# A change to a kernel

A Trainium2 kernel in Tile. Each change is traced through the code before it is run; then its result is given, and at the end why.

## The inputs

From the reference program:

~~~python
kernel_name = 'mk_adj_preln_d4_adj_64_76e23d'
~~~

The reference program's inputs, by name, type and shape:

~~~text
x: float32 [16, 1024, 64]
adj: float32 [16, 1024, 1024]
nodemask: bool [16, 1024]
L0_gnn_t: float32 []
L0_gnn_W1: float32 [128, 64]
L0_gnn_b1: float32 [64]
L0_gnn_W2: float32 [64, 64]
L0_gnn_b2: float32 [64]
L0_gnn_E1: float32 [128, 64]
L0_gnn_be1: float32 [64]
L0_gnn_E2: float32 [64, 1]
L0_gnn_be2: float32 [1]
L2_gnn_W1: float32 [64, 128]
L2_gnn_b1: float32 [128]
L2_gnn_W2: float32 [128, 64]
L2_gnn_b2: float32 [64]
L3_gnn_W_neighbors: float32 [64, 64]
L3_gnn_W_self: float32 [64, 64]
L3_gnn_bias: float32 [1, 64]
~~~

## The kernel

This version passes the check below. Parts that the changes do not touch are left out, as marked.

~~~python
from contextlib import ExitStack
import concourse.bass as bass
import concourse.tile as tile
from concourse import mybir
from concourse._compat import with_exitstack
F32 = mybir.dt.float32
F16 = mybir.dt.float16
BF = mybir.dt.bfloat16
I32 = mybir.dt.int32
U16 = mybir.dt.uint16
U8 = mybir.dt.uint8
AF = mybir.ActivationFunctionType
ALU = mybir.AluOpType
AX = mybir.AxisListType
P = 128
C = 64
NB = 8
N = 1024
G = 32
L = 32
NCG = 16
NK = 6
NP = 4
T_THRESH = 10.0
F_ID, F_SW, F_ROW, F_LIDX, F_SGN, F_S2, F_RK, F_END = 0, 128, 380, 385, 386, 387, 403, 915
B_SW, B_SW2, B_LB, B_END = 0, 252, 504, 3576
H_ID, H_OFF, H_ONE, H_G, H_PI, H_END = 0, 128, 256, 384, 516, 1028
I16 = mybir.dt.int16
GROUPS = [(0, 1, 38, 17), (1, 1, 20, 15), (2, 2, 18, 12), (4, 2, 16, 10), (6, 2, 13, 1)]
E_ID, E_ONE, E_CAP, E_LOW, E_CN, E_Q, E_END = 0, 128, 256, 264, 272, 280, 320
J_ID, J_BIG, J_OFF, J_ST, J_ROW, J_ONE, J_PI, J_NI, J_END = 0, 128, 256, 384, 896, 1920, 2048, 2176, 2184
PLACES = [22, 20, 18, 17, 16, 14, 13, 12]
PACKS = [(22, 2, 64), (24, 4, 32), (28, 10, 12)]
KB = 4
def _span(cap, low):
    return (low - 1) // 4, -(-3 * (cap - 1) // 4)
def _network(cap, low):
    n = 1
    while n < cap:
# ... lines 40 to 60 left out
def _patterns(items):
# ... lines 62 to 66 left out
            def run(start, v):
                row = [start]
                while (z := (*x[:2], row[-1][2] + v[0], row[-1][3] + v[1])) in left:
                    row.append(z)
                return row
# ... lines 72 to 85 left out
    return out
def _program(cap, low):
    home, out = [0] * cap, []
    for layer in _network(cap, low):
        for greater in (True, False):
            items = [(home[i], home[j], i, j) for i, j, a, b in layer if (a if greater else b)]
            out += [(greater, p) for p in _patterns(items)]
        for i, j, _, _ in layer:
            home[i] ^= 1
            home[j] ^= 1
    lo, hi = _span(cap, low)
    return out, _patterns([(home[q], 0, q, q - lo) for q in range(lo, hi + 1)])
QT = sum((_span(cap, low)[1] + 1 - _span(cap, low)[0]) * n for _, n, cap, low in GROUPS)
@with_exitstack
def general_path(ctx: ExitStack, tc: tile.TileContext, t: dict, out: bass.AP):
    nc = tc.nc
    x_in, adj, nodemask = t["x"], t["adj"], t["nodemask"]
    B = x_in.shape[0]
    const = ctx.enter_context(tc.tile_pool(name="const", bufs=1))
    loads = ctx.enter_context(tc.tile_pool(name="loads", bufs=3))
    graph = ctx.enter_context(tc.tile_pool(name="graph", bufs=1))
    nodes = ctx.enter_context(tc.tile_pool(name="nodes", bufs=2))
    srt = ctx.enter_context(tc.tile_pool(name="srt", bufs=2))
    wpool = ctx.enter_context(tc.tile_pool(name="wpool", bufs=2))
    work = ctx.enter_context(tc.tile_pool(name="work", bufs=2))
    rows = ctx.enter_context(tc.tile_pool(name="rows", bufs=1))
    psum = ctx.enter_context(tc.tile_pool(name="psum", bufs=1, space=bass.MemoryType.PSUM))
    dram = ctx.enter_context(tc.tile_pool(name="dram", bufs=2, space=bass.MemoryType.DRAM))
    def bank(dt=F32):
        return psum.tile([P, 2048 // mybir.dt.size(dt)], dt, tag="t", name="pt", bufs=2)
    def big(shape, dt):
        return work.tile(shape, dt, tag="big", name="big", bufs=4)
    def mid(shape, dt):
        return work.tile(shape, dt, tag="mid", name="mid", bufs=4)
    cf = const.tile([P, F_END], F32, name="cf")
    nc.sync.dma_start(cf, t["cf"])
    cb = const.tile([P, B_END], BF, name="cb")
    nc.scalar.dma_start(cb, t["cb"])
    ch = const.tile([P, H_END], F16, name="ch")
    nc.scalar.dma_start(ch, t["ch"])
    identf, identh = cf[:, F_ID:F_ID + P], ch[:, H_ID:H_ID + P]
# ... lines 127 to 133 left out
    def swin(table, o):
        return table[:, 124 - o:252 - o]
    sw_f, sw_b, sw_b256 = cf[:, F_SW:F_SW + 252], cb[:, B_SW:B_SW + 252], cb[:, B_SW2:B_SW2 + 252]
    eps = const.tile([P, 1], F32, name="eps")
    nc.vector.memset(eps, 1e-5)
    def weight(name, n):
        w = const.tile([n, t[name].shape[1]], F32, name=name)
        nc.gpsimd.dma_start(w, t[name])
        return w
    def column(name, n):
        w = const.tile([n, 1], F32, name=name)
        nc.gpsimd.dma_start(w, t[name].rearrange("(n o) -> n o", o=1))
        return w
    def along(name, src):
        w = const.tile([P, C], F32, name=name)
        nc.gpsimd.dma_start(w, bass.AP(tensor=src.tensor, offset=src.offset, ap=[[0, P], [1, C]]))
        return w[:, None, :].to_broadcast([P, NB, C])
    w01, w02 = weight("L0_gnn_W1", 2 * C), weight("L0_gnn_W2", C)
    b01, b02 = column("L0_gnn_b1", C), along("b02", t["L0_gnn_b2"])
    w21, w22 = weight("L2_gnn_W1", C), weight("L2_gnn_W2", P)
    b21, b22 = column("L2_gnn_b1", P), along("b22", t["L2_gnn_b2"])
    w3n, w3s = weight("L3_gnn_W_neighbors", C), weight("L3_gnn_W_self", C)
    b3 = along("b3", t["L3_gnn_bias"])
    mask8 = const.tile([B * NB, P], U8, name="mask8")
    nc.gpsimd.dma_start(mask8, nodemask.rearrange("b (i p) -> (b i) p", p=P))
    maskf = const.tile([B * NB, P], F32, name="maskf")
# ... lines 160 to 162 left out
    mask = const.tile([P, B, NB], F32, name="mask")
    nc.vector.tensor_copy(mask.rearrange("p b i -> p (b i)"), pm[:, :B * NB])
    def preln(x):
        ha = nodes.tile([P, NB, C + 1], F32, name="ha")
        s = nodes.tile([P, 4, NB], F32, name="stat")
        xc = mid([P, NB, C], F32)
        sq = mid([P, NB, C], F32)
        nc.vector.tensor_reduce(s[:, 0], x, AX.X, ALU.add)
        nc.vector.tensor_scalar(s[:, 1], s[:, 0], 1.0 / C, None, op0=ALU.mult)
        nc.vector.tensor_tensor(xc, x, s[:, 1, :, None].to_broadcast([P, NB, C]), ALU.subtract)
        nc.scalar.activation(sq, xc, AF.Square)
        nc.vector.tensor_reduce(s[:, 2], sq, AX.X, ALU.add)
        nc.scalar.activation(s[:, 3], s[:, 2], AF.Sqrt, bias=eps, scale=1.0 / C)
        nc.vector.reciprocal(s[:, 2], s[:, 3])
        nc.vector.tensor_tensor(xc, xc, s[:, 2, :, None].to_broadcast([P, NB, C]), ALU.mult)
        nc.vector.tensor_scalar(ha[:, :, :C], xc, 0.0, None, op0=ALU.max)
        nc.gpsimd.memset(ha[:, :, C:], 1.0)
        return ha
    def transposed(h, dst):
        for q in range(2):
            p = bank()
            for u in range(4):
                nc.tensor.transpose(p[:C, u * P:(u + 1) * P], h[:, 4 * q + u, :C], identf)
            nc.scalar.copy(dst[:, q * 512:(q + 1) * 512], p[:C, :])
    def messages(h, adjt, dst, p0):
        for q in range(2):
            p = bank()
            for j in range(NB):
                nc.tensor.matmul(p[p0:p0 + C, :], h[:, j, :C], adjt[:, j, q * 512:(q + 1) * 512],
                                 start=j == 0, stop=j == NB - 1)
            nc.scalar.copy(dst[:, q * 512:(q + 1) * 512], p[p0:p0 + C, :])
    def per_node(p, lhs, w):
        for i in range(NB):
            nc.tensor.matmul(p[:, i * C:(i + 1) * C], lhs[:, i * P:(i + 1) * P], w, start=True, stop=True)
        return p.rearrange("p (i c) -> p i c", c=C)
    def load_graph(b):
        adjt = graph.tile([P, NB, N], F32, name="adjt")
        validt = graph.tile([P, NB, N], F16, name="validt")
        rems = [work.tile([P, NB // 2, N], U8, tag="cd", name="rem") for _ in range(2)]
        for i in range(NB):
            a = loads.tile([P, N], F32, name="a")
# ... lines 204 to 218 left out
            si = nodes.tile([P, 2], I32, name="si")
            nc.vector.tensor_scalar(si[:, 0:1], cum[:, N - 1:N], 1.0, None, op0=ALU.add)
            nc.vector.tensor_scalar(si[:, 1:2], si[:, 0:1], 1, None, op0=ALU.arith_shift_right)
            sf = nodes.tile([P, 4], F32, name="sf")
# ... lines 223 to 241 left out
        deg = graph.tile([P, 3, NB], F32, name="deg")
# ... lines 243 to 248 left out
        return adjt, validt, deg[:, 2]
    def layer0(x, adjt):
        ha = preln(x)
        zt = big([P, N], F32)
        transposed(ha, zt[:C])
        messages(ha, adjt, zt[C:], C)
        th = big([C, N], F32)
# ... lines 256 to 259 left out
        dh = per_node(bank(), th, w02)
        nc.vector.tensor_tensor(x, x, b02, ALU.add)
        nc.vector.tensor_tensor(x, x, dh, ALU.add)
    def layer1(x, adjt):
        ha = preln(x)
        den = nodes.tile([P, NB], F32, name="den")
# ... lines 266 to 285 left out
    def network(key, pay):
        def exchange(a, b, lo, hi, pa, pb, plo, phi, shape):
# ... lines 288 to 292 left out
            m = srt.tile([P, 512], F16, name="sm", bufs=1)
            d = srt.tile([P, 512], F16, name="sd", bufs=1)
# ... lines 295 to 303 left out
        def fresh():
            return (srt.tile([P, 512], F32, name="sk"),
                    None if pay is None else srt.tile([P, 512], F16, name="sp"))
        def step(size, mirror):
            nonlocal key, pay
            h = size // 2
            k2, p2 = fresh()
            def halves(v):
                if v is None:
                    return None, None
                v = v.rearrange("p (u v) -> p u v", v=size)
                return v[:, :, :h], (v[:, :, size - 1:h - 1:-1] if mirror else v[:, :, h:])
            (a, b), (lo, hi), (pa, pb), (plo, phi) = map(halves, (key, k2, pay, p2))
            exchange(a, b, lo, hi, pa, pb, plo, phi, (512 // size, h))
            key, pay = k2, p2
# ... lines 319 to 343 left out
    def rank_nodes(ha):
        key = srt.tile([P, 512], F32, name="sk")
# ... lines 346 to 360 left out
        scratch = dram.tile([G, C, L], F32, name="scratch")
# ... lines 362 to 364 left out
        split = srt.tile([P, 3, NCG, L], BF, name="split", bufs=1)
# ... lines 366 to 369 left out
        key = srt.tile([P, 512], F32, name="sk")
# ... lines 371 to 385 left out
        buk = srt.tile([P, NB, NCG, 4], F16, name="buk", bufs=1)
        bits = srt.tile([P, NP, NB, NCG, 4], F16, name="bits", bufs=1)
# ... lines 388 to 398 left out
    def positions(validt):
        kb = rows.tile([P, NK, N], F16, name="kb")
        kr = rows.tile([P, 512], F16, name="kr")
        coef = rows.tile([P, 512], F32, name="coef")
# ... lines 403 to 422 left out
    def bucket_weights(cg, buk, bits):
        bk = buk[:, :, cg, None, :]
        oh = wpool.tile([P, NB, G + 1, 4], BF, name="oh")
        nc.vector.tensor_tensor(oh, bk.to_broadcast([P, NB, G + 1, 4]),
                                iota_g[:, None].to_broadcast([P, NB, G + 1, 4]), ALU.is_equal)
        below = wpool.tile([P, NB, G, 4], BF, name="below")
        nc.vector.tensor_tensor(below, bk.to_broadcast([P, NB, G, 4]),
                                iota_g[:, None, 1:].to_broadcast([P, NB, G, 4]), ALU.is_lt)
        edge = wpool.tile([P, NB, G, 4], BF, name="edge", bufs=1)
        nc.vector.tensor_tensor(edge, oh[:, :, 1:], oh[:, :, :G], ALU.subtract)
        pieces = [wpool.tile([P, NB, G, 4], BF, name="piece", bufs=5) for _ in range(NP)]
# ... lines 434 to 438 left out
    def ts(o, a, s0, op0, s1=None, op1=None):
        if op1 is None:
            nc.vector.tensor_scalar(o, a, s0, None, op0=op0)
        else:
            nc.vector.tensor_scalar(o, a, s0, s1, op0=op0, op1=op1)
    SHR, AND = ALU.logical_shift_right, ALU.bitwise_and
    def bit_counts(w):
        c1, c2, c4, u = (rows.tile([P, 512], U16, name=n) for n in ("c1", "c2", "c4", "tmp"))
        tt = nc.vector.tensor_tensor
        ts(u, w, 1, SHR, 0x5555, AND)
        tt(c1, w, u, ALU.subtract)
        ts(u, c1, 2, SHR, 0x3333, AND)
        ts(c2, c1, 0x3333, AND)
        tt(c2, c2, u, ALU.add)
        ts(u, c2, 4, SHR)
        tt(c4, c2, u, ALU.add)
        ts(c4, c4, 0x0F0F, AND)
        return c1, c2, c4, u
    def select_bit(w0, w1, r):
        tt = nc.vector.tensor_tensor
        m, s, v = (rows.tile([P, 512], U16, name=n) for n in ("m", "s", "v"))
        def descend(n, first=False):
            tt(m, r, v, ALU.is_ge)
            tt(v, v, m, ALU.mult)
            tt(r, r, v, ALU.subtract)
            if first:
                ts(s, m, float(n), ALU.mult)
            else:
                ts(v, m, float(n), ALU.mult)
                tt(s, s, v, ALU.add)
# ... lines 469 to 475 left out
        top = rows.tile([P, 512], U16, name="top")
# ... lines 477 to 485 left out
        place = rows.tile([P, 512], BF, name="place", bufs=2)
        tt(place, s, top, ALU.add)
        return place
    def quantiles(ha, validt, split, buk, bits, kb, kr, coef):
        res = nodes.tile([P, NB, C], F32, name="res", bufs=1)
        for cgp in range(NCG // 2):
            acc = [psum.tile([P, 512], F32, name=n) for n in ("cu", "h0", "h1")]
            below_k = []
            for tl in range(4):
# ... lines 495 to 497 left out
                cd = work.tile([P, 2 + NP, 512], F16, name="cd")
                for i, w in enumerate(weights):
                    p = psum.tile([P, 512], F32, name="pg", bufs=2)
# ... lines 501 to 508 left out
                for k in range(NK):
                    pr = work.tile([P, 1 + NP, 512], BF, name="pr")
# ... lines 511 to 518 left out
            w0, w1, r = (rows.tile([P, 512], U16, name=n) for n in ("w0", "w1", "r"))
# ... lines 520 to 523 left out
            val = psum.tile([P, 512], F32, name="val")
            for tl in range(4):
                g, h = divmod(tl, 2)
                cg = 2 * cgp + g
                if h == 0:
                    tab = work.tile([P, 3, L, 4], BF, name="tab")
# ... lines 530 to 553 left out
            def part(v, h):
                v = v[:, 4 * h:4 * h + 4, :C].rearrange("p f (c g) -> p f g c", g=NCG)
                return v[:, :, 2 * cgp:2 * cgp + 2, :]
# ... lines 557 to 559 left out
    def layer2(b, x, validt):
        ha = preln(x)
        split, buk, bits = rank_nodes(ha)
        res = quantiles(ha, validt, split, buk, bits, *positions(validt))
        rt = big([P, N], F32)
        transposed(res, rt[:C])
        h1 = big([P, N], F32)
# ... lines 567 to 574 left out
        nc.vector.tensor_tensor(x, x, o[:, 0], ALU.add)
    def layer3(x, adjt, inv_deg):
        ha = preln(x)
        ht = big([P, N], F32)
        transposed(ha, ht[:C])
        mt = big([C, N], F32)
        messages(ha, adjt, mt, 0)
        o = big([P, 2, NB, C], F32)
        zn = per_node(bank(), mt, w3n)
        nc.vector.tensor_tensor(o[:, 0], zn, inv_deg[:, :, None].to_broadcast([P, NB, C]), ALU.mult)
        zs = per_node(bank(), ht[:C], w3s)
# ... lines 586 to 588 left out
    for b in range(B):
        x = nodes.tile([P, NB, C], F32, name="x")
        nc.gpsimd.dma_start(x, x_in[b].rearrange("(i p) c -> p i c", p=P))
        adjt, validt, inv_deg = load_graph(b)
# ... lines 593 to 598 left out
def direct_path(ctx: ExitStack, tc: tile.TileContext, t: dict, out: bass.AP, flag):
    nc = tc.nc
    x_in, adj, nodemask = t["x"], t["adj"], t["nodemask"]
    B = x_in.shape[0]
    const = ctx.enter_context(tc.tile_pool(name="const", bufs=1))
    loads = ctx.enter_context(tc.tile_pool(name="loads", bufs=2))
    graph = ctx.enter_context(tc.tile_pool(name="graph", bufs=1))
    nodes = ctx.enter_context(tc.tile_pool(name="nodes", bufs=2))
    lists = ctx.enter_context(tc.tile_pool(name="lists", bufs=2))
    work = ctx.enter_context(tc.tile_pool(name="work", bufs=2))
    raws = ctx.enter_context(tc.tile_pool(name="raws", bufs=1))
    psum = ctx.enter_context(tc.tile_pool(name="psum", bufs=1, space=bass.MemoryType.PSUM))
    dram = ctx.enter_context(tc.tile_pool(name="dram", bufs=2, space=bass.MemoryType.DRAM))
    tt, ts, act = nc.vector.tensor_tensor, nc.vector.tensor_scalar, nc.scalar.activation
    cf = const.tile([P, E_END], F32, name="ef")
    nc.sync.dma_start(cf, t["ef"])
    ch = const.tile([P, J_END], F16, name="eh")
    nc.scalar.dma_start(ch, t["eh"])
    identf, onesf = cf[:, E_ID:E_ID + P], cf[:, E_ONE:E_ONE + P]
# ... lines 618 to 622 left out
    eps = const.tile([P, 1], F32, name="eps")
    nc.vector.memset(eps, 1e-5)
    zero = const.tile([1, C], F32, name="zero")
    nc.vector.memset(zero, 0.0)
    bad = const.tile([P, NB], F32, name="bad")
    nc.vector.memset(bad, 0.0)
    def weight(name, n):
        w = const.tile([n, t[name].shape[1]], F32, name=name)
        nc.gpsimd.dma_start(w, t[name])
        return w
    def column(name, n):
        w = const.tile([n, 1], F32, name=name)
        nc.gpsimd.dma_start(w, t[name].rearrange("(n o) -> n o", o=1))
        return w
    def along(name, src):
        w = const.tile([P, C], F32, name=name)
        nc.gpsimd.dma_start(w, bass.AP(tensor=src.tensor, offset=src.offset, ap=[[0, P], [1, C]]))
        return w[:, None, :].to_broadcast([P, NB, C])
    w01, w02 = weight("L0_gnn_W1", 2 * C), weight("L0_gnn_W2", C)
    b01, b02 = column("L0_gnn_b1", C), along("b02", t["L0_gnn_b2"])
    w21, w22 = weight("L2_gnn_W1", C), weight("L2_gnn_W2", P)
    b21, b22 = column("L2_gnn_b1", P), along("b22", t["L2_gnn_b2"])
    w3n, w3s = weight("L3_gnn_W_neighbors", C), weight("L3_gnn_W_self", C)
    b3 = along("b3", t["L3_gnn_bias"])
    mask8 = lists.tile([B * NB, P], U8, tag="ab", name="mask8")
    nc.gpsimd.dma_start(mask8, nodemask.rearrange("b (i p) -> (b i) p", p=P))
    maskf = lists.tile([B * NB, P], F32, tag="ab", name="maskf")
    nc.vector.tensor_copy(maskf, mask8)
    pm = psum.tile([P, 512], F32, tag="t", name="pt", bufs=3)
    nc.tensor.transpose(pm[:, :B * NB], maskf, identf[:B * NB, :B * NB])
    mask = const.tile([P, B, NB], F32, name="mask")
# ... lines 654 to 656 left out
    clk = Clock()
    def after(dve=0.0, pe=0.0, act=0.0, lat=0.3):
        clk.dve += dve
        at = clk.dve
        if pe:
            clk.pe = at = max(clk.pe, at) + pe
        if act:
            clk.act = at = max(clk.act, at) + act
        return at + lat
    def bank(dt=F32):
        return psum.tile([P, 2048 // mybir.dt.size(dt)], dt, tag="t", name="pt", bufs=3)
    def bank2():
        return psum.tile([P, N], F32, tag="t2", name="pt2", bufs=2)
    def big(u, shape):
        return work.tile(shape, F32, tag=f"big{u}", name="big", bufs=2)
    def mid(u, shape):
        return work.tile(shape, F32, tag=f"mid{u}", name="mid", bufs=2)
    def preln(u, x, ha):
        s = nodes.tile([P, 4, NB], F32, name="stat")
        xc = mid(u, [P, NB, C])
        sq = mid(u, [P, NB, C])
        nc.vector.tensor_reduce(s[:, 0], x, AX.X, ALU.add)
        ts(s[:, 1], s[:, 0], 1.0 / C, None, op0=ALU.mult)
        tt(xc, x, s[:, 1, :, None].to_broadcast([P, NB, C]), ALU.subtract)
        act(sq, xc, AF.Square)
        yield after(1.5, act=0.65)
        nc.vector.tensor_reduce(s[:, 2], sq, AX.X, ALU.add)
        act(s[:, 3], s[:, 2], AF.Sqrt, bias=eps, scale=1.0 / C)
        yield after(0.7, act=1.0)
        nc.vector.reciprocal(s[:, 2], s[:, 3])
        tt(xc, xc, s[:, 2, :, None].to_broadcast([P, NB, C]), ALU.mult)
        act(ha[:, :, :C], xc, AF.Relu)
        yield after(0.9, act=0.65)
    def transposed(h, dst):
        for q in range(2):
            p = bank()
            for u in range(4):
                nc.tensor.transpose(p[:C, u * P:(u + 1) * P], h[:, 4 * q + u, :C], identf)
            nc.scalar.copy(dst[:, q * 512:(q + 1) * 512], p[:C, :])
        clk.pe = max(clk.pe, clk.dve) + 3
        clk.act = max(clk.act, clk.pe) + 1.2
    def messages(h, adjt, dst, p0, n=C):
        p = bank2()
        for j in range(NB):
            for q in range(2):
                s = slice(q * 512, (q + 1) * 512)
                nc.tensor.matmul(p[p0:p0 + n, s], h[:, j, :n], adjt[:, j, s], start=j == 0, stop=j == NB - 1)
        nc.scalar.copy(dst, p[p0:p0 + n, :])
    def per_node(p, lhs, w):
        for i in range(NB):
            nc.tensor.matmul(p[:, i * C:(i + 1) * C], lhs[:, i * P:(i + 1) * P], w, start=True, stop=True)
        return p.rearrange("p (i c) -> p i c", c=C)
    state = [dict() for _ in range(B)]
    done = set()
    queued = []
    def load_rows(k):
        if k < B * NB:
            a = loads.tile([P, N], F32, name="a", bufs=3)
            nc.sync.dma_start(a, adj[k // NB, k % NB * P:(k % NB + 1) * P, :])
            queued.append(a)
    def adjacency(b):
        g = state[b]
        adjt = graph.tile([P, NB, N], F32, name="adjt")
        nb = graph.tile([P, NB, N], F16, name="nb")
        mn = nodes.tile([P, 3, NB], F32, name="mn")
        for i in range(NB):
# ... lines 723 to 726 left out
            for q in range(2):
                p = bank()
                for u in range(4):
                    j = 4 * q + u
                    nc.tensor.transpose(p[:, u * P:(u + 1) * P], a[:, j * P:(j + 1) * P], identf)
                nc.scalar.copy(adjt[:, 4 * q:4 * q + 4, i * P:(i + 1) * P],
                               p.rearrange("p (u m) -> p u m", m=P))
            load_rows(NB * b + i + 3)
# ... lines 735 to 738 left out
        g.update(adjt=adjt, at=clk.act)
        done.add(("rows", b))
        si = nodes.tile([P, 2, NB], I32, name="si")
        sf = nodes.tile([P, 4, NB], F32, name="sf")
# ... lines 743 to 752 left out
        gone = graph.tile([P, NB, N], F16, name="gone")
        def flipped(i):
            nbt = lists.tile([P, NB, P], F16, name="nbt")
            p = bank(F16)
            for j in range(NB):
                nc.tensor.transpose(p[:, j * P:(j + 1) * P], nb[:, i, j * P:(j + 1) * P], identh)
            nc.scalar.copy(nbt, p.rearrange("p (j m) -> p j m", m=P))
            return nbt
        nbt = flipped(0)
        waiting = None
        for i in range(NB):
            following = flipped(i + 1) if i + 1 < NB else None
            p = bank2()
            for j in range(NB):
                o, e = j * P, (j // 4 + 1) * 512
                nc.tensor.matmul(p[:, o:e], nbt[:, j, :], stair[:, :e - o], start=j % 4 == 0, stop=j % 4 == 3)
            ab = lists.tile([P, N], F16, name="ab")
            for q in range(2):
                s = slice(q * 512, (q + 1) * 512)
                act(ab[:, s], p[:, s], AF.Abs, bias=sf[:, 2 + q, i:i + 1], scale=2.0)
            nbt = following
            ready = after(0, pe=3.7, act=2.4)
            if waiting:
                yield waiting[2]
                ts(gone[:, waiting[0], :], waiting[1], sf[:, 1, waiting[0]:waiting[0] + 1], -1.0,
                   op0=ALU.is_equal, op1=ALU.mult)
                clk.dve += 0.5
            waiting = (i, ab, ready)
        yield waiting[2]
        ts(gone[:, waiting[0], :], waiting[1], sf[:, 1, waiting[0]:waiting[0] + 1], -1.0,
           op0=ALU.is_equal, op1=ALU.mult)
        clk.dve += 0.5
        keys_d = dram.tile([N, N], F16, name="keys_d")
        ms = nodes.tile([P, NB], F32, name="ms")
        for i in range(NB):
            p = bank2()
            for q in range(2):
# ... lines 790 to 797 left out
                if i // 4 == q:
                    nc.tensor.matmul(p[:, i * P:(i + 1) * P], identh, big_i, start=False, stop=True)
            act(nb[:, i, :], p, AF.Relu)
            nc.sync.dma_start(keys_d[i * P:(i + 1) * P], nb[:, i, :])
            act(p, p, AF.Sign, accum_out=ms[:, i:i + 1])
            yield after(0, pe=4.5, act=2.3) - 4.0
        mv = nodes.tile([P, NB], F32, name="mv")
        act(mv, ms, AF.Copy, bias=512.0, scale=0.5)
        yield clk.act + 0.3
        key = nodes.tile([P, NB], F32, name="key")
        nc.vector.scalar_tensor_tensor(key, ms, 512.0, cn8, op0=ALU.mult, op1=ALU.add)
        neg = nodes.tile([P, NB], F32, name="neg")
        ts(neg, key, -1.0, None, op0=ALU.mult)
        p = bank2()
        for q in range(2):
            spread = lists.tile([P, 4, P], F32, tag="ab", name="spread")
            tt(spread, identf[:, None, :].to_broadcast([P, 4, P]),
               key[:, 4 * q:4 * q + 4, None].to_broadcast([P, 4, P]), ALU.mult)
            nc.tensor.matmul(p[:, q * 512:(q + 1) * 512], onesf, spread.rearrange("p j m -> p (j m)"),
                             start=True, stop=True)
        over = nodes.tile([P, NB], F32, name="over")
        for i in range(NB):
            sink = lists.tile([P, N], F16, tag="ab", name="sink")
            act(sink, p, AF.Sign, bias=neg[:, i:i + 1], accum_out=over[:, i:i + 1])
        yield after(1.6, pe=1.3, act=10.5)
        pos = nodes.tile([P, NB], I32, name="pos", bufs=5)
        ts(pos, over, 0.5, 511.5, op0=ALU.mult, op1=ALU.add)
        pi = nodes.tile([P, 2, NB], I32, name="pi")
        ts(pi[:, 0], pos, P - 1, None, op0=ALU.bitwise_and)
        ts(pi[:, 1], pos, 7, None, op0=ALU.arith_shift_right)
        ph = nodes.tile([P, 2, NB], F16, name="ph")
        nc.vector.tensor_copy(ph, pi)
        low = lists.tile([P, NB, P], F16, tag="ab", name="low")
        tt(low, pidx[:, None, :].to_broadcast([P, NB, P]), ph[:, 0, :, None].to_broadcast([P, NB, P]), ALU.is_equal)
        high = nodes.tile([P, NB, NB], F16, name="high")
        tt(high, pidx[:, None, :NB].to_broadcast([P, NB, NB]), ph[:, 1, :, None].to_broadcast([P, NB, NB]),
           ALU.is_equal)
        both = nodes.tile([P, 2, NB, NB], F16, name="both")
# ... lines 836 to 841 left out
        m = nodes.tile([P, NB], F32, name="m", bufs=3)
        nc.scalar.copy(m, p[:, NB:2 * NB])
        yield after(2.3, pe=1.2, act=0.2) - 0.2
        node = nodes.tile([P, NB], I32, name="node", bufs=3)
# ... lines 846 to 849 left out
    def neighbour_lists(b):
        g = state[b]
        ks = []
        def load_keys(i):
            if i < NB:
                k = lists.tile([P, N], F16, name="k", bufs=KB)
                nc.gpsimd.indirect_dma_start(k, None, g["keys_d"],
                                             bass.IndirectOffsetOnAxis(ap=g["node"][:, i:i + 1], axis=0))
                clk.pool = max(clk.pool, clk.dve) + 1.3
                ks.append((k, clk.pool + 3.5))
# ... lines 860 to 862 left out
        found = lists.tile([P, total], F32, name="found", bufs=1)
        m = g["m"]
        o = 0
        for b0, n, cap, _ in GROUPS:
            for i in range(b0, b0 + n):
# ... lines 868 to 873 left out
                for r in range(1, -(-cap // 8)):
# ... lines 875 to 880 left out
                    most = nodes.tile([P, 8], U16, name="most")
# ... lines 882 to 888 left out
        index = lists.tile([P, total], I32, name="index")
        ts(index, found, -1.0, float(N), op0=ALU.mult, op1=ALU.add)
        pack_d = dram.tile([len(PACKS), P], I32, name="pack_d")
        pack = nodes.tile([P, len(PACKS)], I32, name="pack")
# ... lines 893 to 896 left out
        s = nodes.tile([P, 2, NB], F32, name="s")
# ... lines 898 to 901 left out
        at = nodes.tile([P, 3, NB], F32, name="at")
        for k in range(3):
            ts(at[:, k], m, (k + 1) / 4, -(k + 1) / 4, op0=ALU.mult, op1=ALU.add)
        far = lists.tile([P, 3, QT], F32, name="far", bufs=1)
        o = 0
        for b0, n, cap, low in GROUPS:
# ... lines 908 to 917 left out
        done.add(("index", b))
        yield after(1.7, act=1.7)
        wts = lists.tile([P, QT], F32, name="wts", bufs=3)
        tt(wts, far[:, 0], far[:, 2], ALU.add)
        tt(wts, wts, far[:, 1], ALU.add)
        clk.dve += 0.4
        g.update(wts=wts)
        done.add(("lists", b))
    def layers(b):
        g = state[b]
        adjt = g["adjt"]
        x = nodes.tile([P, NB, C], F32, name="x", bufs=3)
        nc.sync.dma_start(x, x_in[b].rearrange("(i p) c -> p i c", p=P))
        yield max(g["at"], clk.dve + 3)
        ha = nodes.tile([P, NB, C + 1], F32, name="ha")
        yield from preln(0, x, ha)
        zt = big(0, [P, N])
        transposed(ha, zt[:C])
        messages(ha, adjt, zt[C:], C)
        tt(x, x, b02, ALU.add)
        yield after(0.7, pe=10.5, act=1.1)
        th = big(0, [C, N])
        for q in range(2):
            p = bank()
            nc.tensor.matmul(p[:C, :], w01, zt[:, q * 512:(q + 1) * 512], start=True, stop=True)
            act(th[:, q * 512:(q + 1) * 512], p[:C, :], AF.Tanh, bias=b01)
        dh = per_node(bank(), th, w02)
        yield after(0, pe=1.3, act=2.8) + 2.8
        tt(x, x, dh, ALU.add)
        clk.dve += 0.7
        ha = nodes.tile([P, NB, C + 1], F32, name="ha")
# ... lines 949 to 955 left out
        adjt_d = dram.tile([NB, P, N], F32, name="adjt_d", bufs=5)
        deg = nodes.tile([P, 3, NB], F32, name="deg", bufs=5)
        for j in range(NB):
            act(adjt[:, j], adjt[:, j], AF.Copy, accum_out=deg[:, 0, j:j + 1])
            nc.sync.dma_start(adjt_d[j], adjt[:, j])
        done.add(("adjt", b))
        yield after(0, pe=10.5, act=1.1) + 2.5
        clk.act += 10
        den = nodes.tile([P, NB, 1], F32, name="den")
# ... lines 965 to 972 left out
        ha = nodes.tile([P, NB, C + 1], F32, name="h2", bufs=3)
# ... lines 974 to 983 left out
    def gathers(b):
        g = state[b]
        yield max(g["rows_at"], clk.pool)
        for k, (b0, n, cap, _) in enumerate(GROUPS):
            while not (b == 0 or ("sort", b - 1, k) in done):
                yield None
            raw = raws.tile([P, cap, n * C], F32, name=f"raw{k}")
# ... lines 991 to 997 left out
            if k == 0:
                packed = nodes.tile([P, len(PACKS) * C], F32, name="packed", bufs=1)
# ... lines 1000 to 1003 left out
                rows_d = dram.tile([len(PACKS), P, C], F32, name="rows_d")
# ... lines 1005 to 1024 left out
    def sum_set(dims):
        offsets = [0]
        for c, d, _ in dims:
            offsets = [o + d * k for o in offsets for k in range(c)]
        return offsets
    def view(v, first, dims, w):
        a = v[:, first, :]
        ap = [a.ap[0], *[[s * w, c] for c, s in dims if c > 1], [1, w]]
        if len(ap) > 2 and ap[-2][0] == w:
            ap[-2:] = [[1, w * ap[-2][1]]]
        return bass.AP(tensor=a.tensor, offset=a.offset, ap=ap)
    def sorts(b):
        g = state[b]
        agg_d = dram.tile([N, C], F32, name="agg_d")
        agg = nodes.tile([P, NB, C], F32, name="agg", bufs=1)
        for k, (b0, n, cap, low) in enumerate(GROUPS):
# ... lines 1041 to 1045 left out
            other = work.tile([P, cap, w], F32, tag="other", name="other", bufs=1)
# ... lines 1047 to 1066 left out
            half = nodes.tile([P, C], F32, name="half")
            sums = [agg[:, b0 + ii] for ii in range(n)] if n == 2 else [agg[:, b0], half]
            for e, (s, i, j) in enumerate(places):
                for ii in range(n):
# ... lines 1071 to 1087 left out
    def tail(b):
        g = state[b]
        x, ha, adjt_d = g["x"], g["h2"], g["adjt_d"]
        yield g["agg_at"]
        res = nodes.tile([P, NB, C], F32, name="res", bufs=1)
# ... lines 1093 to 1095 left out
        clk.pool = max(clk.pool, clk.dve) + 10.5
# ... lines 1097 to 1099 left out
        rt = big(1, [C, N])
        transposed(res, rt)
        h1 = big(1, [P, N])
        for q in range(2):
            p = bank()
            nc.tensor.matmul(p, w21, rt[:, q * 512:(q + 1) * 512], start=True, stop=True)
            act(h1[:, q * 512:(q + 1) * 512], p, AF.Relu, bias=b21)
        y = per_node(bank(), h1, w22)
        yield after(0, pe=2.2, act=1.5) + 3.2
        o = mid(1, [P, NB, C])
        tt(o, y, b22, ALU.add)
# ... lines 1111 to 1113 left out
        ats = []
        def load_part(k):
            if k < 2 * NB:
                a = loads.tile([P, 512], F32, name="at", bufs=3)
                nc.sync.dma_start(a, adjt_d[k % NB][:, k // NB * 512:(k // NB + 1) * 512])
                ats.append(a)
        for k in range(3):
            load_part(k)
        ha = nodes.tile([P, NB, C + 1], F32, name="ha")
        yield from preln(1, x, ha)
        ht = big(1, [C, N])
        transposed(ha, ht)
        zs = per_node(bank(), ht, w3s)
        tt(x, x, b3, ALU.add)
        yield after(0.7, pe=3, lat=0.5)
        tt(x, x, zs, ALU.add)
        clk.dve += 0.7
        mt = big(1, [C, N])
        for q in range(2):
            p = psum.tile([P, 512], F32, name="tm")
            for j in range(NB):
                k = NB * q + j
                nc.tensor.matmul(p[:C, :], ha[:, j, :C], ats[k], start=j == 0, stop=j == NB - 1)
                load_part(k + 3)
                clk.pe = max(clk.pe, clk.dve) + 0.65
                if j < NB - 1:
                    yield clk.dve + 2.0
            nc.scalar.copy(mt[:, q * 512:(q + 1) * 512], p[:C, :])
            yield after(0, act=0.6) + 0.1
        zn = per_node(bank(), mt, w3n)
        yield after(0, pe=2.6)
        o = mid(1, [P, NB, C])
        tt(o, zn, g["inv_deg"][:, :, None].to_broadcast([P, NB, C]), ALU.mult)
# ... lines 1147 to 1152 left out
    wcol = const.tile([P, 3], F32, name="wcol")
    for k, w in enumerate((0.25, 0.5, 0.25)):
        nc.vector.memset(wcol[:, k:k + 1], w)
    zcol = const.tile([P, 1], F32, name="zcol")
    nc.vector.memset(zcol, 0.0)
    programs = [_program(cap, low) for _, _, cap, low in GROUPS]
    h_ds = [dram.tile([N + 1, C], F32, name=f"h_d{k}", bufs=1) for k in range(3)]
    for h_d in h_ds:
        nc.gpsimd.dma_start(h_d[N:N + 1], zero)
    def over_graphs(step, *needs):
        for b in range(B):
            while any(b >= back and (what, b - back) not in done for what, back in needs):
                yield None
            yield from step(b)
# ... lines 1167 to 1174 left out
    for k in range(3):
        load_rows(k)
    with tc.manual_schedule():
        ready = [0.0] * len(streams)
# ... lines 1179 to 1194 left out
    one = nodes.tile([P, 1], F32, name="one")
# ... lines 1196 to 1200 left out
def kernel_body(ctx: ExitStack, tc: tile.TileContext, t: dict, out: bass.AP):
    nc = tc.nc
    pool = ctx.enter_context(tc.tile_pool(name="flag", bufs=1))
    flag = pool.tile([1, 1], I32, name="flag")
    direct_path(tc, t, out, flag)
    many = nc.values_load(flag[:1, :1], min_val=0, max_val=P)
    with tc.If(many > 0):
        general_path(tc, t, out)
# ... lines 1209 to 1214 left out
    for b0, n, cap, low in GROUPS:
# ... lines 1216 to 1272 left out
_INS = ['x', 'adj', 'nodemask', 'L0_gnn_W1', 'L0_gnn_b1', 'L0_gnn_W2', 'L0_gnn_b2', 'L2_gnn_W1', 'L2_gnn_b1',
        'L2_gnn_W2', 'L2_gnn_b2', 'L3_gnn_W_neighbors', 'L3_gnn_W_self', 'L3_gnn_bias']
def kernel(**inputs):
# ... lines 1276 to 1285 left out
    for name, a in given.items():
        arrays[f"in_{name}_dram"] = a
        t[name] = nc.dram_tensor(f"in_{name}_dram", a.shape, _mybir.dt.from_np(a.dtype), kind="ExternalInput").ap()
    out = nc.dram_tensor("out_0_dram", given["x"].shape, _mybir.dt.float32, kind="ExternalOutput").ap()
# ... lines 1290 to 1294 left out
~~~

## The check

Each version is built for the chip and then run in the instruction-level simulator with its race detector on. The run must end, and the outputs must be finite and agree with the reference within bounds. A version can fail by a data race, a semaphore race, a deadlock, NaN or inf, wrong values, a read of memory that it has not written, or a refusal by the build. The simulator fills memory that was never written with NaN and refuses most reads of bytes that still belong to an earlier tile. Tile gives a tile its slot at its first write; tiles of one tag take their slots in the order in which the code first writes them, while other ready work may be reordered; a deadlock over slots is found when the kernel is built. The race detector takes semaphore waits and drains, with what follows from them, as order. Queue order serves between TensorE's matmuls and transposes, except in the row-tile case below; on another engine it does not order a compute instruction's write after an earlier compute instruction's read, whatever the distance. It also counts as data races, when nothing orders them, two engines on one PSUM bank and 32-partition quadrant, reads included; two matmuls from different row tiles of one tiling mode into one bank and quadrant; and two Pool instructions in which different Q7 cores both read or both write the same 16 partitions, the cores being counted from each operand's start partition. A wait on an engine's compute instruction covers its earlier compute instructions. Most reads of SBUF or PSUM bytes last written under another tensor's name are refused, padding included.

## Change 1, to the kernel above

~~~diff
--- before.py
+++ after.py
@@ -622,31 +622,37 @@
     jrow, onerow = ch[0:1, J_ROW:J_ROW + N], ch[0:1, J_ONE:J_ONE + P]
     eps = const.tile([P, 1], F32, name="eps")
     nc.vector.memset(eps, 1e-5)
-    zero = const.tile([1, C], F32, name="zero")
-    nc.vector.memset(zero, 0.0)
     bad = const.tile([P, NB], F32, name="bad")
     nc.vector.memset(bad, 0.0)
     def weight(name, n):
         w = const.tile([n, t[name].shape[1]], F32, name=name)
         nc.gpsimd.dma_start(w, t[name])
         return w
-    def column(name, n):
-        w = const.tile([n, 1], F32, name=name)
-        nc.gpsimd.dma_start(w, t[name].rearrange("(n o) -> n o", o=1))
+    def column(name, n, twice=1):
+        w = const.tile([twice * n, 1], F32, name=name)
+        for u in range(twice):
+            nc.gpsimd.dma_start(w[u * n:(u + 1) * n], t[name].rearrange("(n o) -> n o", o=1))
+        return w
+    def both_halves(name, apart=0):
+        w = const.tile([P, t[name].shape[1] + apart], F32, name=name)
+        if apart:
+            nc.vector.memset(w, 0.0)
+        for u in range(2):
+            nc.gpsimd.dma_start(w[u * C:(u + 1) * C, u * apart:u * apart + t[name].shape[1]], t[name])
         return w
     def along(name, src):
         w = const.tile([P, C], F32, name=name)
         nc.gpsimd.dma_start(w, bass.AP(tensor=src.tensor, offset=src.offset, ap=[[0, P], [1, C]]))
         return w[:, None, :].to_broadcast([P, NB, C])
-    w01, w02 = weight("L0_gnn_W1", 2 * C), weight("L0_gnn_W2", C)
-    b01, b02 = column("L0_gnn_b1", C), along("b02", t["L0_gnn_b2"])
-    w21, w22 = weight("L2_gnn_W1", C), weight("L2_gnn_W2", P)
+    w01, w02 = weight("L0_gnn_W1", 2 * C), both_halves("L0_gnn_W2", C)
+    b01, b02 = column("L0_gnn_b1", C, 2), along("b02", t["L0_gnn_b2"])
+    w21, w22 = both_halves("L2_gnn_W1"), weight("L2_gnn_W2", P)
     b21, b22 = column("L2_gnn_b1", P), along("b22", t["L2_gnn_b2"])
-    w3n, w3s = weight("L3_gnn_W_neighbors", C), weight("L3_gnn_W_self", C)
+    w3n, w3s = both_halves("L3_gnn_W_neighbors", C), both_halves("L3_gnn_W_self", C)
     b3 = along("b3", t["L3_gnn_bias"])
-    mask8 = lists.tile([B * NB, P], U8, tag="ab", name="mask8")
+    mask8 = lists.tile([B * NB, P], U8, tag="nbt", name="mask8")
     nc.gpsimd.dma_start(mask8, nodemask.rearrange("b (i p) -> (b i) p", p=P))
-    maskf = lists.tile([B * NB, P], F32, tag="ab", name="maskf")
+    maskf = lists.tile([B * NB, P], F32, tag="ab", name="maskf", bufs=1)
     nc.vector.tensor_copy(maskf, mask8)
     pm = psum.tile([P, 512], F32, tag="t", name="pt", bufs=3)
     nc.tensor.transpose(pm[:, :B * NB], maskf, identf[:B * NB, :B * NB])
@@ -668,7 +674,7 @@
     def bank2():
         return psum.tile([P, N], F32, tag="t2", name="pt2", bufs=2)
     def big(u, shape):
-        return work.tile(shape, F32, tag=f"big{u}", name="big", bufs=2)
+        return work.tile(shape, F32, tag=f"big{u}", name="big", bufs=1)
     def mid(u, shape):
         return work.tile(shape, F32, tag=f"mid{u}", name="mid", bufs=2)
     def preln(u, x, ha):
@@ -702,18 +708,28 @@
                 s = slice(q * 512, (q + 1) * 512)
                 nc.tensor.matmul(p[p0:p0 + n, s], h[:, j, :n], adjt[:, j, s], start=j == 0, stop=j == NB - 1)
         nc.scalar.copy(dst, p[p0:p0 + n, :])
-    def per_node(p, lhs, w):
-        for i in range(NB):
-            nc.tensor.matmul(p[:, i * C:(i + 1) * C], lhs[:, i * P:(i + 1) * P], w, start=True, stop=True)
+    def paired(h, dst):
+        p = bank()
+        for q in range(4):
+            nc.tensor.transpose(p[:, q * P:(q + 1) * P], h[:, 2 * q:2 * q + 2, :].rearrange("p u c -> p (u c)"), identf)
+        nc.scalar.copy(dst, p)
+        clk.pe = max(clk.pe, clk.dve) + 1.5
+        clk.act = max(clk.act, clk.pe) + 0.7
+    def per_node(p, lhs, w, n):
+        o = NB // n * C
+        for i in range(n):
+            nc.tensor.matmul(p[:, i * o:(i + 1) * o], lhs[:, i * P:(i + 1) * P], w, start=True, stop=True)
         return p.rearrange("p (i c) -> p i c", c=C)
+    def even(v, u):
+        return v.rearrange("c (q u p) -> c u q p", u=2, p=P)[:, u]
     state = [dict() for _ in range(B)]
     done = set()
     queued = []
     def load_rows(k):
-        if k < B * NB:
-            a = loads.tile([P, N], F32, name="a", bufs=3)
-            nc.sync.dma_start(a, adj[k // NB, k % NB * P:(k % NB + 1) * P, :])
-            queued.append(a)
+        if k < B * NB // 2:
+            a = loads.tile([P, 2, N], F32, name="a", bufs=2)
+            nc.sync.dma_start(a, adj[k // 4, k % 4 * 2 * P:(k % 4 + 1) * 2 * P, :].rearrange("(u p) n -> p u n", p=P))
+            queued.extend((a[:, 0], a[:, 1]))
     def adjacency(b):
         g = state[b]
         adjt = graph.tile([P, NB, N], F32, name="adjt")
@@ -731,7 +747,8 @@
                     nc.tensor.transpose(p[:, u * P:(u + 1) * P], a[:, j * P:(j + 1) * P], identf)
                 nc.scalar.copy(adjt[:, 4 * q:4 * q + 4, i * P:(i + 1) * P],
                                p.rearrange("p (u m) -> p u m", m=P))
-            load_rows(NB * b + i + 3)
+            if i % 2:
+                load_rows((NB * b + i) // 2 + 2)
             for q in range(2):
                 s = slice(q * 512, (q + 1) * 512)
                 act(nb[:, i, s], nb[:, i, s], AF.Copy, accum_out=mn[:, q, i:i + 1])
@@ -766,20 +783,19 @@
             for j in range(NB):
                 o, e = j * P, (j // 4 + 1) * 512
                 nc.tensor.matmul(p[:, o:e], nbt[:, j, :], stair[:, :e - o], start=j % 4 == 0, stop=j % 4 == 3)
-            ab = lists.tile([P, N], F16, name="ab")
             for q in range(2):
                 s = slice(q * 512, (q + 1) * 512)
-                act(ab[:, s], p[:, s], AF.Abs, bias=sf[:, 2 + q, i:i + 1], scale=2.0)
+                act(gone[:, i, s], p[:, s], AF.Abs, bias=sf[:, 2 + q, i:i + 1], scale=2.0)
             nbt = following
             ready = after(0, pe=3.7, act=2.4)
             if waiting:
-                yield waiting[2]
-                ts(gone[:, waiting[0], :], waiting[1], sf[:, 1, waiting[0]:waiting[0] + 1], -1.0,
+                yield waiting[1]
+                ts(gone[:, waiting[0], :], gone[:, waiting[0], :], sf[:, 1, waiting[0]:waiting[0] + 1], -1.0,
                    op0=ALU.is_equal, op1=ALU.mult)
                 clk.dve += 0.5
-            waiting = (i, ab, ready)
-        yield waiting[2]
-        ts(gone[:, waiting[0], :], waiting[1], sf[:, 1, waiting[0]:waiting[0] + 1], -1.0,
+            waiting = (i, ready)
+        yield waiting[1]
+        ts(gone[:, waiting[0], :], gone[:, waiting[0], :], sf[:, 1, waiting[0]:waiting[0] + 1], -1.0,
            op0=ALU.is_equal, op1=ALU.mult)
         clk.dve += 0.5
         keys_d = dram.tile([N, N], F16, name="keys_d")
@@ -798,7 +814,8 @@
                 if i // 4 == q:
                     nc.tensor.matmul(p[:, i * P:(i + 1) * P], identh, big_i, start=False, stop=True)
             act(nb[:, i, :], p, AF.Relu)
-            nc.sync.dma_start(keys_d[i * P:(i + 1) * P], nb[:, i, :])
+            if i % 2:
+                nc.sync.dma_start(keys_d[(i - 1) * P:(i + 1) * P].rearrange("(u p) n -> p u n", p=P), nb[:, i - 1:i + 1])
             act(p, p, AF.Sign, accum_out=ms[:, i:i + 1])
             yield after(0, pe=4.5, act=2.3) - 4.0
         mv = nodes.tile([P, NB], F32, name="mv")
@@ -810,14 +827,14 @@
         ts(neg, key, -1.0, None, op0=ALU.mult)
         p = bank2()
         for q in range(2):
-            spread = lists.tile([P, 4, P], F32, tag="ab", name="spread")
+            spread = lists.tile([P, 4, P], F32, tag="ab", name="spread", bufs=1)
             tt(spread, identf[:, None, :].to_broadcast([P, 4, P]),
                key[:, 4 * q:4 * q + 4, None].to_broadcast([P, 4, P]), ALU.mult)
             nc.tensor.matmul(p[:, q * 512:(q + 1) * 512], onesf, spread.rearrange("p j m -> p (j m)"),
                              start=True, stop=True)
         over = nodes.tile([P, NB], F32, name="over")
         for i in range(NB):
-            sink = lists.tile([P, N], F16, tag="ab", name="sink")
+            sink = lists.tile([P, N], F16, tag="ab", name="sink", bufs=1)
             act(sink, p, AF.Sign, bias=neg[:, i:i + 1], accum_out=over[:, i:i + 1])
         yield after(1.6, pe=1.3, act=10.5)
         pos = nodes.tile([P, NB], I32, name="pos", bufs=5)
@@ -827,7 +844,7 @@
         ts(pi[:, 1], pos, 7, None, op0=ALU.arith_shift_right)
         ph = nodes.tile([P, 2, NB], F16, name="ph")
         nc.vector.tensor_copy(ph, pi)
-        low = lists.tile([P, NB, P], F16, tag="ab", name="low")
+        low = lists.tile([P, NB, P], F16, tag="ab", name="low", bufs=1)
         tt(low, pidx[:, None, :].to_broadcast([P, NB, P]), ph[:, 0, :, None].to_broadcast([P, NB, P]), ALU.is_equal)
         high = nodes.tile([P, NB, NB], F16, name="high")
         tt(high, pidx[:, None, :NB].to_broadcast([P, NB, NB]), ph[:, 1, :, None].to_broadcast([P, NB, NB]),
@@ -917,7 +934,9 @@
         g.update(index=index, pack=pack)
         done.add(("index", b))
         yield after(1.7, act=1.7)
-        wts = lists.tile([P, QT], F32, name="wts", bufs=3)
+        while b >= 2 and ("sorts", b - 2) not in done:
+            yield None
+        wts = lists.tile([P, QT], F32, name="wts", bufs=2)
         tt(wts, far[:, 0], far[:, 2], ALU.add)
         tt(wts, wts, far[:, 1], ALU.add)
         clk.dve += 0.4
@@ -936,13 +955,13 @@
         messages(ha, adjt, zt[C:], C)
         tt(x, x, b02, ALU.add)
         yield after(0.7, pe=10.5, act=1.1)
-        th = big(0, [C, N])
+        th = mid(0, [P, 512])
+        p = bank()
         for q in range(2):
-            p = bank()
-            nc.tensor.matmul(p[:C, :], w01, zt[:, q * 512:(q + 1) * 512], start=True, stop=True)
-            act(th[:, q * 512:(q + 1) * 512], p[:C, :], AF.Tanh, bias=b01)
-        dh = per_node(bank(), th, w02)
-        yield after(0, pe=1.3, act=2.8) + 2.8
+            nc.tensor.matmul(p[q * C:(q + 1) * C, :], w01, even(zt, q), start=True, stop=True)
+        act(th, p, AF.Tanh, bias=b01)
+        dh = per_node(bank(), th, w02, 4)
+        yield after(0, pe=1.3, act=2.1) + 2.8
         tt(x, x, dh, ALU.add)
         clk.dve += 0.7
         ha = nodes.tile([P, NB, C + 1], F32, name="ha")
@@ -957,7 +976,8 @@
         deg = nodes.tile([P, 3, NB], F32, name="deg", bufs=5)
         for j in range(NB):
             act(adjt[:, j], adjt[:, j], AF.Copy, accum_out=deg[:, 0, j:j + 1])
-            nc.sync.dma_start(adjt_d[j], adjt[:, j])
+            if j % 2:
+                nc.sync.dma_start(adjt_d[j - 1:j + 1].rearrange("u p n -> p u n"), adjt[:, j - 1:j + 1])
         done.add(("adjt", b))
         yield after(0, pe=10.5, act=1.1) + 2.5
         clk.act += 10
@@ -1064,7 +1084,7 @@
             places = []
             for (s, _, i, j), dims in result:
                 places += [(s, i + u, j + u) for u in sum_set(dims)]
-            half = nodes.tile([P, C], F32, name="half")
+            half = nodes.tile([P, C], F32, name="half", bufs=1)
             sums = [agg[:, b0 + ii] for ii in range(n)] if n == 2 else [agg[:, b0], half]
             for e, (s, i, j) in enumerate(places):
                 for ii in range(n):
@@ -1097,14 +1117,14 @@
         yield clk.pool + 3.5
         tt(res, res, ha[:, :, :C], ALU.add)
         clk.dve += 0.7
-        rt = big(1, [C, N])
-        transposed(res, rt)
+        rt = mid(1, [P, 512])
+        paired(res, rt)
         h1 = big(1, [P, N])
-        for q in range(2):
+        for u in range(2):
             p = bank()
-            nc.tensor.matmul(p, w21, rt[:, q * 512:(q + 1) * 512], start=True, stop=True)
-            act(h1[:, q * 512:(q + 1) * 512], p, AF.Relu, bias=b21)
-        y = per_node(bank(), h1, w22)
+            nc.tensor.matmul(p, w21[u * C:(u + 1) * C], rt[u * C:(u + 1) * C], start=True, stop=True)
+            act(even(h1, u), p.rearrange("p (q m) -> p q m", m=P), AF.Relu, bias=b21)
+        y = per_node(bank(), h1, w22, 8)
         yield after(0, pe=2.2, act=1.5) + 3.2
         o = mid(1, [P, NB, C])
         tt(o, y, b22, ALU.add)
@@ -1113,34 +1133,34 @@
         clk.dve += 2.1
         ats = []
         def load_part(k):
-            if k < 2 * NB:
-                a = loads.tile([P, 512], F32, name="at", bufs=3)
-                nc.sync.dma_start(a, adjt_d[k % NB][:, k // NB * 512:(k // NB + 1) * 512])
+            if k < NB:
+                a = loads.tile([P, N], F32, name="at", bufs=3)
+                nc.sync.dma_start(a, adjt_d[k])
                 ats.append(a)
         for k in range(3):
             load_part(k)
-        ha = nodes.tile([P, NB, C + 1], F32, name="ha")
+        ha = nodes.tile([P, NB, C], F32, name="ha")
         yield from preln(1, x, ha)
-        ht = big(1, [C, N])
-        transposed(ha, ht)
-        zs = per_node(bank(), ht, w3s)
+        ht = mid(1, [P, 512])
+        paired(ha, ht)
+        zs = per_node(bank(), ht, w3s, 4)
         tt(x, x, b3, ALU.add)
         yield after(0.7, pe=3, lat=0.5)
         tt(x, x, zs, ALU.add)
         clk.dve += 0.7
-        mt = big(1, [C, N])
-        for q in range(2):
-            p = psum.tile([P, 512], F32, name="tm")
-            for j in range(NB):
-                k = NB * q + j
-                nc.tensor.matmul(p[:C, :], ha[:, j, :C], ats[k], start=j == 0, stop=j == NB - 1)
-                load_part(k + 3)
-                clk.pe = max(clk.pe, clk.dve) + 0.65
-                if j < NB - 1:
-                    yield clk.dve + 2.0
-            nc.scalar.copy(mt[:, q * 512:(q + 1) * 512], p[:C, :])
-            yield after(0, act=0.6) + 0.1
-        zn = per_node(bank(), mt, w3n)
+        p = psum.tile([P, 512], F32, name="tm")
+        for j in range(NB):
+            for q in range(2):
+                nc.tensor.matmul(p[q * C:(q + 1) * C, :], ha[:, j, :], even(ats[j], q),
+                                 start=j == 0, stop=j == NB - 1)
+            load_part(j + 3)
+            clk.pe = max(clk.pe, clk.dve) + 1.3
+            if j < NB - 1:
+                yield clk.dve + 4.0
+        mt = mid(1, [P, 512])
+        nc.scalar.copy(mt, p)
+        yield after(0, act=0.6) + 0.1
+        zn = per_node(bank(), mt, w3n, 4)
         yield after(0, pe=2.6)
         o = mid(1, [P, NB, C])
         tt(o, zn, g["inv_deg"][:, :, None].to_broadcast([P, NB, C]), ALU.mult)
@@ -1158,7 +1178,7 @@
     programs = [_program(cap, low) for _, _, cap, low in GROUPS]
     h_ds = [dram.tile([N + 1, C], F32, name=f"h_d{k}", bufs=1) for k in range(3)]
     for h_d in h_ds:
-        nc.gpsimd.dma_start(h_d[N:N + 1], zero)
+        nc.gpsimd.dma_start(h_d[N:N + 1], w02[:1, C:])
     def over_graphs(step, *needs):
         for b in range(B):
             while any(b >= back and (what, b - back) not in done for what, back in needs):
@@ -1172,7 +1192,7 @@
         over_graphs(neighbour_lists, ("keys", 0), ("gathers", 2), ("sorts", 3)),
         over_graphs(sorts, ("lists", 0)),
     ]
-    for k in range(3):
+    for k in range(2):
         load_rows(k)
     with tc.manual_schedule():
         ready = [0.0] * len(streams)
~~~

### Trace

1. Hunks in order.
- `zero` removed; `column(twice)` and `both_halves` added; w02, w3n, w3s become [128,128], w21 [128,128], b01 [128,1]; mask8 moves to tag "nbt"; tag "ab" gets bufs=1.
- `big` bufs 2→1 (tags big0, big1).
- `paired`, `per_node(n)`, `even` added; `load_rows` loads [P,2,N], bufs=2.
- `load_rows` called on odd i.
- `ab` removed; Abs writes `gone`, compare in place.
- keys_d stores paired.
- spread, sink, low at bufs=1.
- wts bufs 3→2, with a wait on ("sorts", b-2).
- Layer 0: th is mid0 [P,512], one bank, two column halves.
- adjt_d stores paired.
- `half` bufs=1.
- Tail: rt, ht, mt in mid1; "at" [P,N]; ha [P,NB,C]; "tm" with two groups.
- h_d zero row from `w02[:1, C:]`; two preloads.

2. `both_halves`. With apart=C=64 and a [64,64] weight the tile is [128,128], memset to 0; u=0 fills rows 0:64 × cols 0:64, u=1 rows 64:128 × cols 64:128: block diagonal. For w21, apart=0: the old matmul `matmul(p, w21, rt)` gave 128 partitions from K=64, so the weight is [64,128] and both row halves are written whole. `w02[:1, C:]` is partition 0, cols 64:128, written only by the memset under the name of w02: 64 zeros, matching `h_d[N:N + 1]`. `zero` has no other printed use; uses in elided lines cannot be seen.

3. Layer 0 values. `even(zt, q)` splits 1024 as (q=4, u=2, p=128) and takes u: blocks 0,2,4,6 for 0 and 1,3,5,7 for 1, 512 elements. w01 is [128,64]; output `p[0:64]` and `p[64:128]`, start partitions 0 and 64. th[u*64+c, q*128+m] is channel c of block 2q+u. b01 is doubled to 128 rows. `per_node(..., 4)`: o = 8//4*64 = 128; i=0 writes cols 0:128 from th[:, 0:128] times the block diagonal: cols 0:64 are block 0, 64:128 block 1; i=3 writes 384:512, blocks 6, 7. The rearrange with c=64 gives block order 0..7. With n=8, o=64, the old behaviour. Values agree.

4. `paired`. Input `h[:, 2q:2q+2, :]` merged to 128 columns needs a contiguous row: res is [P,NB,C] and the tail's ha is now [P,NB,C], so `(u c)` merges. Output partition u*64+c, column q*128+m: the layout of step 3. All 128×512 of p are written before `nc.scalar.copy(dst, p)`. Tag "ha" is sized to the larger [P,NB,65]; the tail reads only its own tile, wholly written by `act(ha[:, :, :C], xc, AF.Relu)`.

5. Row tiles in the tail. u=0 uses partitions 0:64 of w21 and rt, u=1 partitions 64:128: two row tiles. Do they share a bank? `p = bank()` stands inside the loop, so each has its own tile. With three slots, u=1 may take a slot earlier written from another tile, but only after that tile's release, which depends on its ScalarE or VectorE reader, which waited on the earlier matmul. The first u=0 tile stays live until its Relu, so until then the two differ in bank. `act(even(h1, u), ...)` fills even then odd blocks; h1 is complete for `per_node(..., 8)`.

6. "tm" accumulation. j=0: q=0 start on partitions 0:64, q=1 start on 64:128. Does the second start clear the first group's bits? The Trainium skill, "PSUM — Partial Sum Buffer", states that a first matmul clears only the quadrants it writes and that groups in different quadrants of a bank are independent: quadrants 0-1 against 2-3. Both have K=128, the same row tile; column tiles may share a bank. j=7 stops both; mt has the paired layout for w3n. ats[j] is all of adjt_d[j]; `load_part(j + 3)` follows both readers of ats[j], so the slot of ats[j] is free; j=5..7 load nothing.

7. big at one slot. big0: printed use is zt only; its last readers are the two w01 matmuls. Lines 949 to 955 and 965 to 972 are left out, so further big0 tiles cannot be counted. big1: h1 only, read by `per_node` before the next graph.

8. mid slots, two each. mid0: xc, sq of preln are finished when th is written; th is released by `per_node`, before the next preln. mid1: rt (A), o (B); rt dies at the w21 matmuls, o in elided lines 1111 to 1113; preln takes xc, sq; sq dies at the reduce, xc at the Relu; ht takes one, dies at zs; mt takes one; final o is written while mt may be live: two tiles, two slots. All are 2048 bytes. No cycle shows.

9. Tag "ab" at one slot. maskf dies at the mask transpose. spread q=0 is read by its matmul before spread q=1 is written; each sink has one writer and no reader; sinks need p, which needs both spreads, issued earlier. low follows the last sink; its readers lie in elided 836 to 841, before the next graph's spread in the same stream. mask8 under "nbt" dies at `tensor_copy(maskf, mask8)`, long before the first nbt.

10. `load_rows`. k//4 is the graph, rows k%4*256 to +256. Preload k=0,1: rows 0..3 queued. i=1 loads k=2 (rows 4,5) into the slot of k=0, whose transposes are already issued; i=3 loads 3; i=5 loads 4, graph 1 rows 0,1; i=7 loads 5. For the last graph, k ≥ 4B is skipped. Queue order stays one row per i. The pop sits in lines 723 to 726, left out.

11. `gone` in place. Abs writes gone[:, i] in F16, as `ab` was; the compare for i-1 touches a different slice, with identical input and output patterns, ordered by Tile after the ScalarE write. The previous graph's `gone` is last read in the keys loop of the same stream, earlier in the code, so the earlier first write finds the slot released.

12. Paired stores. i=1 stores nb[:, 0:2] to rows 0:256 with row u*128+p; i=7 rows 768:1024. adjt_d pairs (0,1)..(6,7) cover all eight, before `done.add(("adjt", b))`. Partition stays dim 0 on the SBUF side.

13. wts. wts(b) needs wts(b-2) released, read in sorts(b-2); the new wait delays the write until ("sorts", b-2) is done, a key the needs list already names with `("sorts", 3)`. sorts(b-2) needs ("lists", b-2), earlier in this stream, and ("index", b) is added before the wait, so gathers are not held. `half` at one slot: for n=2 groups it is never written; its use lies in elided lines 1071 to 1087.

14. Space, bytes per partition. Growth: "a" 12288→16384 (+4096), "at" 6144→12288 (+6144), w02, w3n, w3s +256 each (+768): 11008. Savings: big0, big1 4096 each (8192), "ab" 2048, `zero` 256, wts one slot, half 256: at least 10752 plus wts. QT spans: (4,28) 25, (3,15) 13, (2,13) 12×2, (2,12) 11×2, (0,9) 10×2 = 104, so 416 bytes. Savings 11168 exceed growth by 160. PSUM stays 3+4+1 = 8 banks.

15. No printed line leads to a fault. The riskiest new access is the pair of w21 matmuls from row tiles 0 and 64, closed by `p = bank()` inside the u loop; next is the shared "tm" bank, closed by disjoint quadrants. Remaining risk lies in slot cycles on big0 or `half` in elided lines and in the thin space margin. The version is expected to pass.

Verdict before the run: it passes the check (chance of passing: 72 in 100).

### Result

The version passed the check. It also gave the right result on a Trainium2 chip.

## Why change 1 passed

A near version failed with a data race:

~~~text
PsumBankConflict: PSUM bank conflict (core 0): PE WRITE(pt_554) and the earlier PE WRITE(pt_554) both use PSUM bank 2, partitions 0-31, and nothing orders them: the earlier instruction is PE instruction #381 and engine PE is only synchronized with PE instructions through #377. PSUM collision: two Tensor Engine matmuls from different row tiles (stationary operands at SBUF partitions 0 and 64, tiling mode 64x128) write the same PSUM bank quadrant (partitions 0-127 and 0-127) without ordering. The PE array runs different row tiles of one tiling mode concurrently; on trn2 this is NRT error 1004 (PSUM_COLLISION) at 4 or more fp32 columns per matmul and silently wrong sums at 1-2 columns.
[cut]
~~~

From that version to this one (the hunks that bear on the fault; 6 others are left out):

~~~diff
--- before.py
+++ after.py
@@ -636,8 +634,10 @@
             nc.gpsimd.dma_start(w[u * n:(u + 1) * n], t[name].rearrange("(n o) -> n o", o=1))
         return w
-    def both_halves(name):
-        w = const.tile([P, t[name].shape[1]], F32, name=name)
+    def both_halves(name, apart=0):
+        w = const.tile([P, t[name].shape[1] + apart], F32, name=name)
+        if apart:
+            nc.vector.memset(w, 0.0)
         for u in range(2):
-            nc.gpsimd.dma_start(w[u * C:(u + 1) * C], t[name])
+            nc.gpsimd.dma_start(w[u * C:(u + 1) * C, u * apart:u * apart + t[name].shape[1]], t[name])
         return w
     def along(name, src):
@@ -645,9 +645,9 @@
         nc.gpsimd.dma_start(w, bass.AP(tensor=src.tensor, offset=src.offset, ap=[[0, P], [1, C]]))
         return w[:, None, :].to_broadcast([P, NB, C])
-    w01, w02 = weight("L0_gnn_W1", 2 * C), both_halves("L0_gnn_W2")
+    w01, w02 = weight("L0_gnn_W1", 2 * C), both_halves("L0_gnn_W2", C)
     b01, b02 = column("L0_gnn_b1", C, 2), along("b02", t["L0_gnn_b2"])
     w21, w22 = both_halves("L2_gnn_W1"), weight("L2_gnn_W2", P)
     b21, b22 = column("L2_gnn_b1", P), along("b22", t["L2_gnn_b2"])
-    w3n, w3s = both_halves("L3_gnn_W_neighbors"), both_halves("L3_gnn_W_self")
+    w3n, w3s = both_halves("L3_gnn_W_neighbors", C), both_halves("L3_gnn_W_self", C)
     b3 = along("b3", t["L3_gnn_bias"])
     mask8 = lists.tile([B * NB, P], U8, tag="nbt", name="mask8")
@@ -716,12 +716,11 @@
         clk.pe = max(clk.pe, clk.dve) + 1.5
         clk.act = max(clk.act, clk.pe) + 0.7
-    def per_node(p, lhs, w):
-        for i in range(NB):
-            nc.tensor.matmul(p[:, i * C:(i + 1) * C], lhs(i), w(i), start=True, stop=True)
+    def per_node(p, lhs, w, n):
+        o = NB // n * C
+        for i in range(n):
+            nc.tensor.matmul(p[:, i * o:(i + 1) * o], lhs[:, i * P:(i + 1) * P], w, start=True, stop=True)
         return p.rearrange("p (i c) -> p i c", c=C)
-    def by_pairs(v):
-        return lambda i: v[i % 2 * C:i % 2 * C + C, i // 2 * P:(i // 2 + 1) * P]
-    def by_halves(v):
-        return lambda i: v[i // 4 * C:i // 4 * C + C, i % 4 * P:(i % 4 + 1) * P]
+    def even(v, u):
+        return v.rearrange("c (q u p) -> c u q p", u=2, p=P)[:, u]
     state = [dict() for _ in range(B)]
     done = set()
@@ -958,7 +959,7 @@
         p = bank()
         for q in range(2):
-            nc.tensor.matmul(p[q * C:(q + 1) * C, :], w01, zt[:, q * 512:(q + 1) * 512], start=True, stop=True)
+            nc.tensor.matmul(p[q * C:(q + 1) * C, :], w01, even(zt, q), start=True, stop=True)
         act(th, p, AF.Tanh, bias=b01)
-        dh = per_node(bank(), by_halves(th), lambda i: w02[i // 4 * C:i // 4 * C + C])
+        dh = per_node(bank(), th, w02, 4)
         yield after(0, pe=1.3, act=2.1) + 2.8
         tt(x, x, dh, ALU.add)
@@ -1143,5 +1144,5 @@
         ht = mid(1, [P, 512])
         paired(ha, ht)
-        zs = per_node(bank(), by_pairs(ht), lambda i: w3s[i % 2 * C:i % 2 * C + C])
+        zs = per_node(bank(), ht, w3s, 4)
         tt(x, x, b3, ALU.add)
         yield after(0.7, pe=3, lat=0.5)
@@ -1160,5 +1161,5 @@
         nc.scalar.copy(mt, p)
         yield after(0, act=0.6) + 0.1
-        zn = per_node(bank(), by_halves(mt), lambda i: w3n[i // 4 * C:i // 4 * C + C])
+        zn = per_node(bank(), mt, w3n, 4)
         yield after(0, pe=2.6)
         o = mid(1, [P, NB, C])
~~~

The easiest place to break was the new layout that puts two node blocks on partitions 0:64 and 64:128. The near version read each half as its own K=64 stationary operand, `lhs(i)` from `by_halves` or `by_pairs`, and wrote all eight results into one `bank()` tile. Its message names two matmuls on one tile, `pt_554`, with "stationary operands at SBUF partitions 0 and 64, tiling mode 64x128", likely those of a `per_node` call.

The rule comes from the check and from the Trainium skill, "PSUM — Partial Sum Buffer": different row tiles may not write one bank at the same time, and queue order does not separate them. Message and page agree.

This version removes the row tiles there. `both_halves("L0_gnn_W2", C)` builds a [128,128] block-diagonal weight over `nc.vector.memset(w, 0.0)`, and `per_node` takes `lhs[:, i * P:(i + 1) * P]` on all 128 partitions: four K=128 matmuls of 128 columns each, one row tile, so queue order serves. `even` supplies the even and odd block layout this needs. The original kernel was safe because every `lhs` started at partition 0.

The remaining row-tile pair, `w21[u * C:(u + 1) * C]`, gets `p = bank()` inside the `u` loop. A shared tile there was not run.

The trace in hindsight. The forecast was right. Steps 2 and 3 decided it by establishing the block-diagonal weights and the full-partition `per_node`, but only as a check of values: the trace never said that they keep row tiles out of a shared bank, which is where the near version failed. Step 5 applied that rule to the w21 pair, and step 15 ranked that pair first. Steps 7, 8, 9, 10, 11 and 13 rested on left-out lines (further big0 tiles, readers of `o`, `low` and `gone`, the queue pop, `half`); step 14 assumed no left-out allocation mattered. The pass settles the doubts on slot cycles and space.

To carry over. When a change packs data onto partitions 0:64 and 64:128, list the start partition and K of every matmul's operands per PSUM tile: matmuls from different row tiles of one tiling mode that would write one bank and quadrant need separate PSUM tiles, a wait or an explicit drain between them, or one K=128 matmul against a zero-filled block-diagonal weight in their place.
